# A change to a kernel

A Trainium2 kernel in Tile. Each change is traced through the code before it is run; then its result is given, and at the end why.

## The inputs

From the reference program:

~~~python
kernel_name = 'mk_seq_preln_d2_jaxref_r8_fac3f7'
~~~

The reference program's inputs, by name, type and shape:

~~~text
L0_attn_x: float32 [4, 1024, 128]
L0_attn_wq: float32 [128, 128]
L0_attn_bq: float32 [128]
L0_attn_wk: float32 [128, 128]
L0_attn_bk: float32 [128]
L0_attn_wv: float32 [128, 128]
L0_attn_bv: float32 [128]
L0_attn_wo: float32 [128, 128]
L0_attn_bo: float32 [128]
L0_attn_gamma: float32 [128]
L0_attn_beta: float32 [128]
L0_ffn_w1_w: float32 [512, 128]
L0_ffn_w1_s: float32 [512]
L0_ffn_w2_w: float32 [512, 128]
L0_ffn_w2_s: float32 [512]
L0_ffn_h1_w: float32 [512, 512]
L0_ffn_h1_s: float32 [512]
L0_ffn_h2_w: float32 [512, 512]
L0_ffn_h2_s: float32 [512]
L0_ffn_w3_w: float32 [128, 512]
L0_ffn_w3_s: float32 [128]
L1_attn_Wq: float32 [128, 128]
L1_attn_Wk: float32 [128, 128]
L1_attn_Wv: float32 [128, 128]
L1_attn_Wg: float32 [128, 128]
L1_attn_Wgk1: float32 [128, 16]
L1_attn_Wgk2: float32 [16, 128]
L1_attn_bgk2: float32 [128]
L1_attn_g_norm_w: float32 [16]
L1_attn_Wo: float32 [128, 128]
L1_ffn_W1: float32 [128, 32]
L1_ffn_b1: float32 [32]
L1_ffn_W2: float32 [32, 8]
L1_ffn_b2: float32 [8]
L1_ffn_Wa: float32 [8, 128, 512]
L1_ffn_Wb: float32 [8, 512, 128]
~~~

## The kernel

This version passes the check below. Parts that the changes do not touch are left out, as marked.

~~~python
import math
from collections import deque
from contextlib import ExitStack
import concourse.bass as bass
import concourse.tile as tile
from concourse import mybir
from concourse.masks import make_identity
F32 = mybir.dt.float32
F32R = mybir.dt.float32r
I32 = mybir.dt.int32
AF = mybir.ActivationFunctionType
ALU = mybir.AluOpType
AX = mybir.AxisListType
PSUM = bass.MemoryType.PSUM
P = 128
B, S, E = 4, 1024, 128
NT = B * S // P
TPB = S // P
EPS = 1e-5
class Block:
    def __init__(self, ctx: ExitStack, tc: tile.TileContext, ins, out):
        self.tc, self.nc, self.ins, self.out = tc, tc.nc, ins, out
        nc = self.nc
        self.const = ctx.enter_context(tc.tile_pool(name="const", bufs=1))
        self.xs = self.ctile([P, NT, E], "xs")
        self.ident = self.ctile([P, P], "ident")
        make_identity(nc, self.ident)
        self.mhalf = self.ctile([P, 16], "mhalf")
        nc.gpsimd.memset(self.mhalf, -0.5)
    def ctile(self, shape, name, dtype=F32):
        return self.const.tile(shape, dtype, name=name, tag=name)
    def load_x(self, x):
        src = x.rearrange("b s e -> (b s) e").rearrange("(n p) e -> p n e", p=P)
        h = TPB // 2
        for n in range(0, NT, h):
            self.nc.sync.dma_start(self.xs[:, n : n + h, :], src[:, n : n + h, :])
    def row_bcast(self, src, name):
        t = self.ctile([P, src.shape[0]], name)
        self.nc.sync.dma_start(t, src.partition_broadcast(P))
        return t
    def load(self, src, name):
        t = self.ctile(list(src.shape), name)
        self.nc.sync.dma_start(t, src)
        return t
    def load_later_weights(self):
        nc, ins = self.nc, self.ins
        self.ffn0_w, self.ffn0_s = {}, {}
        for name in ("w1", "w2", "h1", "h2", "w3"):
            w = ins[f"L0_ffn_{name}_w"]
            self.ffn0_w[name] = t = self.ctile([P, w.shape[0] // P, w.shape[1]], f"{name}_nat")
            nc.sync.dma_start(t, w.rearrange("(c p) i -> p c i", p=P))
            with nc.allow_non_contiguous_dma(reason="at most 512 words"):
                self.ffn0_s[name] = self.load(
                    ins[f"L0_ffn_{name}_s"].rearrange("(c p) -> p c", p=P), f"{name}_s"
                )
        self.gla_w = {
            name: self.load(ins[f"L1_attn_{name}"], f"g{name}")
            for name in ("Wq", "Wk", "Wv", "Wg", "Wgk1", "Wgk2")
        }
        heads = 8
        wo = ins["L1_attn_Wo"].rearrange("(h j) e -> j h e", h=heads)
        self.gla_w["Wo"] = t = self.ctile([P, E], "gWo")
        for j in range(wo.shape[0]):
            nc.sync.dma_start(t[j * heads : (j + 1) * heads, :], wo[j])
        self.gla_w["bgk2"] = self.load(ins["L1_attn_bgk2"].unsqueeze(1), "gbgk2")
        self.gla_w["g_norm_w"] = self.row_bcast(ins["L1_attn_g_norm_w"], "gg_norm_w")
        self.moe_w = {
            "W1": self.load(ins["L1_ffn_W1"], "mW1"),
            "b1": self.load(ins["L1_ffn_b1"].unsqueeze(1), "mb1"),
            "W2": self.load(ins["L1_ffn_W2"], "mW2"),
            "b2": self.row_bcast(ins["L1_ffn_b2"], "mb2"),
        }
    def norm_stats(self, pool, src, n):
        nc = self.nc
        st = pool.tile([P, n, 6], F32, name="ln_st", tag=f"ln_st{n}")
        mv = pool.tile([P, n, 2], F32, name="ln_mv", tag=f"ln_mv{n}")
        rs = pool.tile([P, n], F32, name="ln_rs", tag=f"ln_rs{n}")
        for i in range(n):
            nc.vector.bn_stats(st[:, i, :], src[:, i, :])
        for i in range(n):
            nc.vector.bn_aggr(mv[:, i, :], st[:, i, :])
        nc.vector.tensor_scalar(rs, mv[:, :, 1], EPS, None, ALU.add)
        nc.gpsimd.tensor_tensor(rs, rs, self.mhalf[:, :n], ALU.pow)
        return mv, rs
    def norm_apply(self, dst, src, mv, rs, i):
        self.nc.vector.tensor_scalar(
            dst, src, mv[:, i, 0:1], rs[:, i : i + 1], ALU.subtract, ALU.mult
        )
    def attention(self):
        tc, nc, ins, xs, ident = self.tc, self.nc, self.ins, self.xs, self.ident
        NC, D, T = 16, 8, 64
        NSET = 2
        NT2 = 4
        KH = 512
        scale = 1.0 / math.sqrt(D)
        with ExitStack() as ctx:
            cp = ctx.enter_context(tc.tile_pool(name="a_const", bufs=1))
            batchp = ctx.enter_context(tc.tile_pool(name="a_batch", bufs=2))
            work = ctx.enter_context(tc.tile_pool(name="a_work", bufs=2))
            expp = ctx.enter_context(tc.tile_pool(name="a_exp", bufs=5))
            ps_big = ctx.enter_context(tc.tile_pool(name="a_psb", bufs=3, space=PSUM))
            ps_acc = ctx.enter_context(tc.tile_pool(name="a_psa", bufs=1, space=PSUM))
            ps_misc = ctx.enter_context(tc.tile_pool(name="a_psm", bufs=1, space=PSUM))
            def ct(shape, name, dtype=F32):
                return cp.tile(shape, dtype, name=name, tag=name)
            wpad = {}
            for key in ("wq", "wk"):
                nat = ct([P, NC, D], f"{key}_nat")
                nc.sync.dma_start(nat, ins[f"L0_attn_{key}"].rearrange("i (c d) -> i c d", d=D))
                wp = ct([P, NC, 4, D], f"{key}_pad")
                nc.vector.tensor_copy(wp, nat.unsqueeze(2).to_broadcast([P, NC, 4, D]))
                wpad[key] = wp.rearrange("p c r d -> p c (r d)")
# ... lines 113 to 152 left out
            def misc():
                return ps_misc.tile([P, 512], F32, name="misc", tag="misc")
            def prepare(hf):
                bt = {}
                for key in ("q", "k"):
                    bt[key] = batchp.tile([P, NSET, NC, T], F32R, name=f"{key}{hf}", tag=key)
                bt["v"] = vaug[hf % 2]
                bt["xnb"] = batchp.tile([P, NT2, E], F32, name=f"xnb{hf}", tag="xnb")
                xn = batchp.tile([P, NT2, E], F32, name=f"xn{hf}", tag="xn", bufs=1)
                xnT = batchp.tile([P, NT2 * P], F32, name=f"xnT{hf}", tag="xnT", bufs=1)
                x_h = xs[:, hf * NT2 : (hf + 1) * NT2, :]
                got = {}
                def stats():
                    got["ln"] = self.norm_stats(work, x_h, NT2)
                def apply():
                    for n in range(NT2):
                        self.norm_apply(xn[:, n, :], x_h[:, n, :], *got["ln"], n)
                    nc.gpsimd.tensor_tensor(
                        bt["xnb"], xn, bo_b.unsqueeze(1).to_broadcast([P, NT2, E]), ALU.add
                    )
                def turn():
                    ps = misc()
                    for n in range(NT2):
                        nc.tensor.transpose(ps[:, n * P : (n + 1) * P], xn[:, n, :], ident)
                    nc.scalar.copy(xnT, ps)
                def project(key, c0):
# ... lines 179 to 190 left out
                    raw = work.tile([P, 4, NSET, T], F32, name="raw", tag="raw")
# ... lines 192 to 198 left out
                    hi = work.tile([P, 4, NSET, T], F32R, name="hi", tag="hi")
# ... lines 200 to 230 left out
            def maxima(s, bt, i):
                mTs[s] = mT = work.tile([P, NC * T], F32R, name="mT", tag="mT")
                qf = bt["q"][:, i].rearrange("p c t -> p (c t)")
                kf = bt["k"][:, i].rearrange("p c t -> p (c t)")
                nm = work.tile([P, 2, 8, 4], F32, name="nm", tag="nm")
                def step(n, jp):
                    ch, kh = n // 2, n % 2
                    ps = ps_big.tile([P, 2, KH], F32, name="mx", tag="big")
# ... lines 239 to 250 left out
                def place(h):
                    mp = mxpad[h]
                    def turn():
                        ps = misc()
                        for c in range(4):
                            nc.tensor.transpose(ps[:, c * P : (c + 1) * P], mp[:, c, :], ident)
                        nc.scalar.copy(mT[:, h * KH : (h + 1) * KH], ps)
                    sl = slice(4 * h, 4 * h + 4)
                    least = work.tile([P, 4, 4], F32, name="least", tag="least")
                    nc.vector.tensor_tensor(least, nm[:, 0, sl, :], nm[:, 1, sl, :], ALU.min)
                    hi = work.tile([P, 4, 4], F32R, name="mhi", tag="mhi")
# ... lines 262 to 274 left out
            def finish(hf, i, qh, oacc, ctok, xnb):
                got = {}
                def evacuate():
                    got["o"] = work.tile([P, KH], F32, name="o", tag="o", bufs=1)
                    nc.scalar.copy(got["o"], oacc)
                def normalize():
# ... lines 281 to 286 left out
                    rc = work.tile([P, 4, 4], F32, name="rc", tag="rc")
# ... lines 288 to 298 left out
                def project():
                    ps = misc()
                    for h in range(2):
                        nc.tensor.transpose(ps[:, h * P : (h + 1) * P], ctok[:, h, :], ident)
                    ctxT = work.tile([P, 2 * P], F32, name="ctxT", tag="ctxT")
                    nc.scalar.copy(ctxT, ps[:, : 2 * P])
                    got["cT"] = ctxT
                def output():
# ... lines 307 to 315 left out
                    y = work.tile([P, 2, E], F32, name="y", tag="y")
# ... lines 317 to 324 left out
                def residual():
                    y = got["y"]
                    z = work.tile([P, 2, E], F32, name="z", tag="z")
                    for h in range(2):
                        self.norm_apply(z[:, h, :], y[:, h, :], *got["ln"], h)
                    n0 = hf * NT2 + 2 * i
                    xt = xs[:, n0 : n0 + 2, :]
                    def row(t):
                        return t.unsqueeze(1).to_broadcast([P, 2, E])
                    nc.gpsimd.tensor_tensor(z, z, row(gamma_b), ALU.mult)
                    nc.gpsimd.tensor_tensor(z, z, row(beta_b), ALU.add)
                    nc.gpsimd.tensor_tensor(xt, xt, z, ALU.add)
# ... lines 337 to 340 left out
            def weighted(pend):
                for j in range(4):
                    nc.tensor.matmul(
                        pend["oacc"][32 * j : 32 * j + 32, :],
                        pend["v"][:, j, pend["ch"], :],
                        pend["p"][j // 2][:, j % 2, :],
                        start=pend["ch"] == 0,
                        stop=pend["ch"] == 7,
                    )
                if pend["ch"] == 7:
                    pend["finish"]()
# ... lines 352 to 357 left out
            LEAD = 10
            def all_maxima():
                for s, (hf, i) in enumerate(sets):
                    while i == 0 and ahead:
                        ahead.popleft()[1]()
                    yield from maxima(s, halves[hf], i)
# ... lines 364 to 374 left out
            def others():
                for queue in (after, ahead):
                    if queue:
                        banks, f = queue.popleft()
                        f()
                        if banks:
                            return
            pend = None
            for s, (hf, i) in enumerate(sets):
# ... lines 384 to 389 left out
                ctok = work.tile([P, 2, E], F32, name="ctok", tag="ctok")
                for qh in range(2):
                    oacc = ps_acc.tile([P, KH], F32, name="oacc", tag="oacc")
                    for ch in range(8):
                        mT = mTs[s]
                        pt = []
                        for jp in range(2):
                            ps = ps_big.tile([P, 2, KH], F32, name="sc", tag="big")
                            for jj in range(2):
                                rows = slice(32 * (2 * jp + jj), 32 * (2 * jp + jj) + 32)
                                nc.tensor.matmul(
# ... lines 401 to 403 left out
                                    start=True,
                                    stop=False,
                                )
                            for jj in range(2):
                                rows = slice(32 * (2 * jp + jj), 32 * (2 * jp + jj) + 32)
                                nc.tensor.matmul(
                                    ps[:, jj, :],
                                    ones[rows, :],
                                    mT[rows, qh * KH : (qh + 1) * KH],
                                    start=False,
                                    stop=True,
                                )
                            pr = expp.tile([P, 2, KH], F32, name="pr", tag="pr")
                            nc.scalar.activation(pr, ps, AF.Exp, scale=scale)
                            pt.append(pr)
                            next(follow, None)
                            if jp:
                                if pend:
                                    weighted(pend)
                            else:
                                others()
                        pend = dict(
                            oacc=oacc, v=cur["v"][:, 4 * i : 4 * i + 4], ch=ch, p=pt,
                            finish=(lambda a=(hf, i, qh, oacc, ctok, cur["xnb"]): finish(*a))
                            if ch == 7 else None,
                        )
            manual.__exit__(None, None, None)
            weighted(pend)
            while after:
                after.popleft()[1]()
    def turned_norm(self, pool, ps_pool, src, tag, n, keep=None):
        nc = self.nc
        mv, rs = self.norm_stats(pool, src, n)
        xn = keep
        if xn is None:
            xn = pool.tile([P, n, E], F32, name=f"{tag}n", tag=f"{tag}n")
        out = pool.tile([P, n * P], F32, name=f"{tag}T", tag=f"{tag}T")
        for h in range(0, n, 4):
            ps = ps_pool.tile([P, 512], F32, name=f"{tag}ps", tag="turn")
            for k in range(4):
                self.norm_apply(xn[:, h + k, :], src[:, h + k, :], mv, rs, h + k)
                nc.tensor.transpose(ps[:, k * P : (k + 1) * P], xn[:, h + k, :], self.ident)
            nc.vector.tensor_copy(out[:, h * P : (h + 4) * P], ps)
        return out
    def ffn0(self):
        tc, nc, xs, ident = self.tc, self.nc, self.xs, self.ident
        FC, TB = 4, 512
        w_nat = self.ffn0_w
        with ExitStack() as ctx:
            cp = ctx.enter_context(tc.tile_pool(name="f_const", bufs=1))
            work = ctx.enter_context(tc.tile_pool(name="f_work", bufs=2))
            ps_t = ctx.enter_context(tc.tile_pool(name="f_pst", bufs=2, space=PSUM))
            ps_m = ctx.enter_context(tc.tile_pool(name="f_psm", bufs=6, space=PSUM))
            wT = {}
            for name in ("w1", "w2", "h1", "h2", "w3"):
                nat = w_nat[name]
                oc_n, ic_n = nat.shape[1], nat.shape[2] // P
                t = cp.tile([P, ic_n, oc_n * P], F32, name=f"{name}T", tag=f"{name}T")
                for ic in range(ic_n):
                    ps = ps_t.tile([P, 512], F32, name="wps", tag="turn")
                    for oc in range(oc_n):
                        nc.tensor.transpose(
                            ps[:, oc * P : (oc + 1) * P], nat[:, oc, ic * P : (ic + 1) * P], ident
                        )
                    nc.any.tensor_copy(t[:, ic, :], ps[:, : oc_n * P])
                wT[name] = t
            sc = self.ffn0_s
            def linear(name, src, oc):
                ps = ps_m.tile([P, TB], F32, name="mm", tag="mm")
                n = wT[name].shape[1]
                for ic in range(n):
                    nc.tensor.matmul(
                        ps,
                        wT[name][:, ic, oc * P : (oc + 1) * P],
                        src[:, ic, :],
                        start=ic == 0,
                        stop=ic == n - 1,
                    )
                return ps
            def col(name, oc):
                return sc[name][:, oc : oc + 1]
            n_blocks = B * S // TB
            turned = self.turned_norm(work, ps_t, xs[:, 0:4, :], "f", 4)
            for blk in range(n_blocks):
                xT = turned.unsqueeze(1)
                h = work.tile([P, FC, TB], F32, name="h", tag="h")
                for oc in range(FC):
                    gate = linear("w1", xT, oc)
                    val = linear("w2", xT, oc)
                    sg = work.tile([P, TB], F32, name="sg", tag="sg")
                    nc.scalar.activation(sg, gate, AF.Silu, scale=col("w1", oc))
                    nc.vector.scalar_tensor_tensor(
                        h[:, oc, :], val, col("w2", oc), sg, ALU.mult, ALU.mult
                    )
                if blk + 1 < n_blocks:
                    n1 = 4 * (blk + 1)
                    turned = self.turned_norm(work, ps_t, xs[:, n1 : n1 + 4, :], "f", 4)
                for name in ("h1", "h2"):
                    g = work.tile([P, FC, TB], F32, name=f"g_{name}", tag=f"g_{name}")
                    for oc in range(FC):
                        ps = linear(name, h, oc)
                        nc.scalar.activation(g[:, oc, :], ps, AF.Gelu, scale=col(name, oc))
                    h = g
                ps = linear("w3", h, 0)
                yT = work.tile([P, TB], F32, name="yT", tag="yT")
                nc.vector.tensor_scalar(yT, ps, col("w3", 0), None, ALU.mult)
                self.add_turned(ps_t, yT, 4 * blk)
    def add_turned(self, ps_pool, yT, n0):
        nc = self.nc
        ps = ps_pool.tile([P, 512], F32, name="yps", tag="turn")
        for k in range(4):
            nc.tensor.transpose(ps[:, k * P : (k + 1) * P], yT[:, k * P : (k + 1) * P], self.ident)
        xt = self.xs[:, n0 : n0 + 4, :]
        nc.vector.tensor_tensor(xt, ps.rearrange("p (k e) -> p k e", k=4), xt, ALU.add)
    def gla(self):
        tc, nc, xs, ident = self.tc, self.nc, self.xs, self.ident
        H, HK, HV, GLR, HB = 8, 16, 16, 16, 512
        NH = S // HB
        with ExitStack() as ctx:
            cp = ctx.enter_context(tc.tile_pool(name="g_const", bufs=1))
            batchp = ctx.enter_context(tc.tile_pool(name="g_batch", bufs=2))
            work = ctx.enter_context(tc.tile_pool(name="g_work", bufs=2))
            ps_t = ctx.enter_context(tc.tile_pool(name="g_pst", bufs=2, space=PSUM))
            ps_v = ctx.enter_context(tc.tile_pool(name="g_psv", bufs=4, space=PSUM))
            ps_o = ctx.enter_context(tc.tile_pool(name="g_pso", bufs=1, space=PSUM))
            def ct(shape, name):
                return cp.tile(shape, F32, name=name, tag=name)
            nat = self.gla_w
            wgk1, wgk2, wo = nat["Wgk1"], nat["Wgk2"], nat["Wo"]
            bgk, gn_row = nat["bgk2"], nat["g_norm_w"]
            eps = ct([P, 1], "geps")
            nc.vector.memset(eps, EPS)
            wg = ct([P, HV, H], "gWg_p")
            nc.vector.tensor_copy(wg, nat["Wg"].rearrange("i (h j) -> i j h", h=H))
            wv_rep = ct([P, HV, H, HK], "gWv_rep")
            nc.vector.tensor_copy(
                wv_rep,
                nat["Wv"].rearrange("i (h j) -> i j h", h=H).unsqueeze(3)
                .to_broadcast([P, HV, H, HK]),
            )
            sel = ct([P, 4, 4, H], "gsel")
            nc.vector.memset(sel, 0.0)
            for a in range(4):
                nc.vector.tensor_reduce(
                    sel[:, a, a, :], ident.rearrange("p (h k) -> p h k", k=HK), AX.X, ALU.add
                )
            hmask = ct([P, H], "ghmask")
            nc.vector.tensor_reduce(
                hmask, ident.rearrange("p (j h) -> p h j", h=H), AX.X, ALU.add
            )
            mean = ct([P, HV, H], "gmean")
# ... lines 555 to 562 left out
            def bank(name):
                return ps_t.tile([P, HB], F32, name=name, tag="turn")
            def prepare(b):
                n0 = b * TPB
                xT = self.turned_norm(batchp, ps_t, xs[:, n0 : n0 + TPB, :], "g", TPB)
                qT = batchp.tile([P, S], F32, name="qT", tag="qT")
                kT = batchp.tile([P, S], F32, name="kT", tag="kT")
                dec = batchp.tile([P, S], F32, name="dec", tag="dec")
                low = work.tile([P, S], F32, name="low", tag="low", bufs=1)
                nc.scalar.preload_act_table_set("natural_log_exp_and_others")
                for hb in range(NH):
                    cols = slice(hb * HB, (hb + 1) * HB)
                    ps = bank("qps")
                    nc.tensor.matmul(ps, nat["Wq"], xT[:, cols], start=True, stop=True)
                    nc.scalar.mul(qT[:, cols], ps, HK ** -0.5)
                    ps = bank("kps")
                    nc.tensor.matmul(ps, nat["Wk"], xT[:, cols], start=True, stop=True)
                    nc.scalar.copy(kT[:, cols], ps)
                    ps = bank("lps")
                    nc.tensor.matmul(ps[:GLR], wgk1, xT[:, cols], start=True, stop=True)
                    lr = work.tile([GLR, HB], F32, name="lr", tag="lr")
                    nc.vector.tensor_copy(lr, ps[:GLR])
                    ps = bank("zps")
                    nc.tensor.matmul(ps, wgk2, lr, start=True, stop=True)
                    nc.vector.tensor_scalar(low[:, cols], ps, bgk, 0.0, ALU.add, ALU.min)
                    nc.scalar.activation(dec[:, cols], ps, AF.Abs, bias=bgk)
                nc.scalar.activation(dec, dec, AF.Exp, scale=-1.0)
                nc.scalar.activation(dec, dec, AF.Ln, bias=1.0)
                nc.gpsimd.tensor_tensor(low, low, dec, ALU.subtract)
                nc.scalar.activation(dec, low, AF.Exp, scale=1.0 / 16.0)
                return xT, qT, kT, dec
            cur = prepare(0)
            for b in range(B):
                xT, qT, kT, dec = cur
                acc = [ps_o.tile([P, HB], F32, name=f"acc{hb}", tag=f"acc{hb}") for hb in range(NH)]
                def gather(a, qhs):
                    for hb in range(NH):
                        for jq in range(4):
                            nc.tensor.matmul(
                                acc[hb][32 * jq : 32 * jq + 32, :],
                                sel[:, a].rearrange("p a h -> p (a h)"),
                                qhs[jq][:, hb * HB : (hb + 1) * HB],
                                start=a == 0,
                                stop=a == 3,
                            )
                pend = None
                for a in range(4):
                    qhs = []
                    for jq in range(4):
                        j = 4 * jq + a
                        kv = work.tile([P, S], F32, name="kv", tag="kv")
                        for hb in range(NH):
                            cols = slice(hb * HB, (hb + 1) * HB)
                            vr = ps_v.tile([P, HB], F32, name="vr", tag="vr")
# ... lines 617 to 624 left out
                        hs = work.tile([P, S], F32, name="hs", tag="hs")
                        nc.vector.tensor_tensor_scan(hs, dec, kv, 0.0, ALU.mult, ALU.add)
                        qh = work.tile([P, S], F32, name="qh", tag="qh", bufs=8)
# ... lines 628 to 632 left out
                if b + 1 < B:
                    cur = prepare(b + 1)
                gather(*pend)
                gated = work.tile([P, S], F32, name="gated", tag="gated")
                rms = work.tile([P, S], F32, name="rms", tag="rms", bufs=1)
                for hb in range(NH):
                    cols = slice(hb * HB, (hb + 1) * HB)
                    nc.scalar.activation(rms[:, cols], acc[hb], AF.Square)
                    ps = bank("ms")
                    nc.tensor.matmul(
                        ps, mean.rearrange("p j h -> p (j h)"), rms[:, cols], start=True, stop=True
                    )
                    nc.scalar.activation(rms[:, cols], ps, AF.Ln, bias=eps)
                nc.scalar.activation(rms, rms, AF.Exp, scale=-0.5)
                for hb in range(NH):
                    cols = slice(hb * HB, (hb + 1) * HB)
                    nc.vector.scalar_tensor_tensor(
                        gated[:, cols], acc[hb], gn, rms[:, cols], ALU.mult, ALU.mult
                    )
                    ps = bank("gps")
                    nc.tensor.matmul(
                        ps, wg.rearrange("p j h -> p (j h)"), xT[:, cols], start=True, stop=True
                    )
                    sg = work.tile([P, HB], F32, name="sg", tag="sg")
                    nc.scalar.activation(sg, ps, AF.Silu)
                    nc.gpsimd.tensor_tensor(gated[:, cols], gated[:, cols], sg, ALU.mult)
                    ps = bank("ops")
                    for k in range(4):
                        lo = hb * HB + k * P
                        nc.tensor.matmul(
                            ps[:, k * E : (k + 1) * E],
                            gated[:, lo : lo + P],
                            wo,
                            start=True,
                            stop=True,
                        )
                    n0 = b * TPB + 4 * hb
                    xt = xs[:, n0 : n0 + 4, :]
                    nc.vector.tensor_tensor(xt, ps.rearrange("p (k e) -> p k e", k=4), xt, ALU.add)
    def moe(self):
        tc, nc, ins, xs = self.tc, self.nc, self.ins, self.xs
        Z, K, RH, FF, FC, TB = 8, 3, 32, 512, 4, 512
        with ExitStack() as ctx:
            cp = ctx.enter_context(tc.tile_pool(name="m_const", bufs=1))
            batchp = ctx.enter_context(tc.tile_pool(name="m_batch", bufs=2))
            work = ctx.enter_context(tc.tile_pool(name="m_work", bufs=2))
            ps_t = ctx.enter_context(tc.tile_pool(name="m_pst", bufs=2, space=PSUM))
            ps_h = ctx.enter_context(tc.tile_pool(name="m_psh", bufs=4, space=PSUM))
            ps_z = ctx.enter_context(tc.tile_pool(name="m_psz", bufs=2, space=PSUM))
            def ct(shape, name, dtype=F32):
                return cp.tile(shape, dtype, name=name, tag=name)
            w1, b1, w2, b2 = (self.moe_w[k] for k in ("W1", "b1", "W2", "b2"))
            before = ct([P, Z, Z], "mbefore")
            nc.vector.memset(before, 0.0)
            zone = ct([P, Z], "mzone")
            rank_no = ct([P, K, Z], "mrank_no")
            for e in range(Z):
                if e:
                    nc.vector.memset(before[:, e, :e], 1.0)
                nc.vector.memset(zone[:, e : e + 1], float(e * P))
            for k in range(K):
                nc.vector.memset(rank_no[:, k, :], float(k))
            row_i = ct([P, 1], "mrow_i", I32)
            nc.gpsimd.iota(row_i, [[0, 1]], base=0, channel_multiplier=1)
            row_f = ct([P, 1], "mrow_f")
            nc.vector.tensor_copy(row_f, row_i)
            wa_rows = ins["L1_ffn_Wa"].rearrange("e d f -> (e d) f")
            wb_rows = ins["L1_ffn_Wb"].rearrange("e (p c) d -> (e p) (c d)", c=FC)
            def route(b, xT):
                pooled = work.tile([P, 1], F32, name="pooled", tag="pooled")
                nc.vector.tensor_reduce(pooled, xT, AX.X, ALU.add)
                ps = ps_t.tile([P, 512], F32, name="r1", tag="turn")
                nc.tensor.matmul(ps[:RH, 0:1], w1, pooled, start=True, stop=True)
                hid = work.tile([RH, 1], F32, name="hid", tag="hid")
                nc.scalar.activation(hid, ps[:RH, 0:1], AF.Tanh, bias=b1, scale=1.0 / S)
                hid_all = work.tile([RH, P], F32, name="hid_all", tag="hid_all")
                nc.vector.tensor_copy(hid_all, hid.to_broadcast([RH, P]))
                ps = ps_t.tile([P, 512], F32, name="r2", tag="turn")
                nc.tensor.matmul(ps[:, :Z], hid_all, w2, start=True, stop=True)
                lg = work.tile([P, Z], F32, name="lg", tag="lg")
                nc.vector.tensor_tensor(lg, ps[:, :Z], b2, ALU.add)
                nmax = work.tile([P, 1], F32, name="nmax", tag="nmax")
                nc.vector.tensor_reduce(nmax, lg, AX.X, ALU.max, negate=True)
                pr = work.tile([P, Z], F32, name="pr", tag="pr")
                nc.scalar.activation(pr, lg, AF.Exp, bias=nmax)
                tot = work.tile([P, 1], F32, name="tot", tag="tot")
# ... lines 719 to 723 left out
                gt = work.tile([P, Z, Z], F32, name="gt", tag="gt")
                eq = work.tile([P, Z, Z], F32, name="eq", tag="eq")
# ... lines 726 to 729 left out
                rank = work.tile([P, Z], F32, name="rank", tag="rank")
                nc.vector.tensor_reduce(rank, gt, AX.X, ALU.add)
                hot = work.tile([P, K, Z], F32, name="hot", tag="hot")
# ... lines 733 to 735 left out
                pick = work.tile([P, K, Z], F32, name="pick", tag="pick")
# ... lines 737 to 739 left out
                wt = work.tile([P, K], F32, name="wt", tag="wt")
# ... lines 741 to 747 left out
                at = work.tile([P, K], F32, name="at", tag="at")
                nc.vector.tensor_reduce(at, hot, AX.X, ALU.add)
                nc.vector.tensor_scalar(at, at, row_f, None, ALU.add)
                at_i = work.tile([P, K], I32, name="at_i", tag="at_i")
                nc.vector.tensor_copy(at_i, at)
                zones = []
                for k in range(K):
                    wa = batchp.tile([P, FF], F32, name=f"wa{k}", tag=f"wa{k}")
                    wb = batchp.tile([P, FC * E], F32, name=f"wb{k}", tag=f"wb{k}")
# ... lines 757 to 766 left out
            def prepare(b):
                x_b = xs[:, b * TPB : (b + 1) * TPB, :]
                xn = batchp.tile([P, TPB, E], F32, name="xn", tag="xn")
                xT = self.turned_norm(batchp, ps_t, x_b, "m", TPB, keep=xn)
                zones = route(b, xT)
                nc.gpsimd.tensor_tensor(x_b, x_b, xn, ALU.add)
                return xT, zones
            dst = self.out.rearrange("b s e -> (b s) e").rearrange("(n p) e -> p n e", p=P)
            cur = prepare(0)
            for b in range(B):
                xT, zones = cur
                for hb in range(S // TB):
                    zT = ps_z.tile([P, TB], F32, name="zT", tag="zT")
                    steps = [(k, fc) for k in range(K) for fc in range(FC)]
                    pend = []
                    def down():
                        n, g = pend.pop(0)
                        k, fc = steps[n]
                        nc.tensor.matmul(
                            zT,
                            zones[k][1][:, fc * E : (fc + 1) * E],
                            g,
                            start=n == 0,
                            stop=n == len(steps) - 1,
                        )
                    for n, (k, fc) in enumerate(steps):
                        ps = ps_h.tile([P, TB], F32, name="up", tag="up")
                        nc.tensor.matmul(
                            ps,
                            zones[k][0][:, fc, :],
                            xT[:, hb * TB : (hb + 1) * TB],
                            start=True,
                            stop=True,
                        )
                        g = work.tile([P, TB], F32, name="g", tag="g", bufs=4)
                        nc.scalar.activation(g, ps, AF.Gelu_apprx_tanh)
                        pend.append((n, g))
                        if len(pend) > 2:
                            down()
                    if hb == 0 and b + 1 < B:
                        cur = prepare(b + 1)
                    while pend:
                        down()
                    zS = work.tile([P, TB], F32, name="zS", tag="zS")
                    nc.vector.tensor_copy(zS, zT)
                    n0 = b * TPB + 4 * hb
                    self.add_turned(ps_t, zS, n0)
                    nc.sync.dma_start(dst[:, n0 : n0 + 4, :], xs[:, n0 : n0 + 4, :])
def tile_block(tc, ins, out):
    with ExitStack() as ctx:
        k = Block(ctx, tc, ins, out)
        k.load_x(ins["L0_attn_x"])
        k.attention()
        k.ffn0()
        k.gla()
        k.moe()
_INS = [
    "L0_attn_x", "L0_attn_wq", "L0_attn_bq", "L0_attn_wk", "L0_attn_bk", "L0_attn_wv",
    "L0_attn_bv", "L0_attn_wo", "L0_attn_bo", "L0_attn_gamma", "L0_attn_beta",
    "L0_ffn_w1_w", "L0_ffn_w1_s", "L0_ffn_w2_w", "L0_ffn_w2_s", "L0_ffn_h1_w", "L0_ffn_h1_s",
    "L0_ffn_h2_w", "L0_ffn_h2_s", "L0_ffn_w3_w", "L0_ffn_w3_s",
    "L1_attn_Wq", "L1_attn_Wk", "L1_attn_Wv", "L1_attn_Wg", "L1_attn_Wgk1", "L1_attn_Wgk2",
    "L1_attn_bgk2", "L1_attn_g_norm_w", "L1_attn_Wo",
    "L1_ffn_W1", "L1_ffn_b1", "L1_ffn_W2", "L1_ffn_b2", "L1_ffn_Wa", "L1_ffn_Wb",
]
def kernel(**inputs):
    import numpy as np
    import concourse.bacc as bacc
    from concourse.bass_utils import run_bass_kernel_spmd
    nc = bacc.Bacc("TRN2", target_bir_lowering=False, num_devices=1)
    arrays, args = {}, {}
    for name in _INS:
        a = np.ascontiguousarray(inputs[name])
        arrays[f"in_{name}"] = a
        args[name] = nc.dram_tensor(
            f"in_{name}", a.shape, mybir.dt.from_np(a.dtype), kind="ExternalInput"
        ).ap()
    out = nc.dram_tensor("out_0", (B, S, E), F32, kind="ExternalOutput").ap()
    with tile.TileContext(nc) as tc:
        tile_block(tc, args, out)
    r = run_bass_kernel_spmd(nc, [arrays], core_ids=[0])
    return r.results[0]["out_0"]
~~~

## The check

Each version is built for the chip and then run in the instruction-level simulator with its race detector on. The run must end, and the outputs must be finite and agree with the reference within bounds. A version can fail by a data race, a semaphore race, a deadlock, NaN or inf, wrong values, a read of memory that it has not written, or a refusal by the build. The simulator fills memory that was never written with NaN and refuses most reads of bytes that still belong to an earlier tile. Tile gives a tile its slot at its first write; tiles of one tag take their slots in the order in which the code first writes them, while other ready work may be reordered; a deadlock over slots is found when the kernel is built. The race detector takes semaphore waits and drains, with what follows from them, as order. Queue order serves between TensorE's matmuls and transposes, except in the row-tile case below; on another engine it does not order a compute instruction's write after an earlier compute instruction's read, whatever the distance. It also counts as data races, when nothing orders them, two engines on one PSUM bank and 32-partition quadrant, reads included; two matmuls from different row tiles of one tiling mode into one bank and quadrant; and two Pool instructions in which different Q7 cores both read or both write the same 16 partitions, the cores being counted from each operand's start partition. A wait on an engine's compute instruction covers its earlier compute instructions. Most reads of SBUF or PSUM bytes last written under another tensor's name are refused, padding included.

## Change 1, to the kernel above

~~~diff
--- before.py
+++ after.py
@@ -59,11 +59,13 @@
         }
         heads = 8
         wo = ins["L1_attn_Wo"].rearrange("(h j) e -> j h e", h=heads)
+        self.gla_w["Wo_nat"] = self.load(ins["L1_attn_Wo"], "gWo_nat")
         self.gla_w["Wo"] = t = self.ctile([P, E], "gWo")
         for j in range(wo.shape[0]):
             nc.sync.dma_start(t[j * heads : (j + 1) * heads, :], wo[j])
         self.gla_w["bgk2"] = self.load(ins["L1_attn_bgk2"].unsqueeze(1), "gbgk2")
         self.gla_w["g_norm_w"] = self.row_bcast(ins["L1_attn_g_norm_w"], "gg_norm_w")
+        self.mild = self.ctile([1, 1], "mild", I32)
         self.moe_w = {
             "W1": self.load(ins["L1_ffn_W1"], "mW1"),
             "b1": self.load(ins["L1_ffn_b1"].unsqueeze(1), "mb1"),
@@ -445,7 +447,7 @@
                 nc.tensor.transpose(ps[:, k * P : (k + 1) * P], xn[:, h + k, :], self.ident)
             nc.vector.tensor_copy(out[:, h * P : (h + 4) * P], ps)
         return out
-    def ffn0(self):
+    def ffn0(self, behind=None):
         tc, nc, xs, ident = self.tc, self.nc, self.xs, self.ident
         FC, TB = 4, 512
         w_nat = self.ffn0_w
@@ -508,6 +510,8 @@
                 yT = work.tile([P, TB], F32, name="yT", tag="yT")
                 nc.vector.tensor_scalar(yT, ps, col("w3", 0), None, ALU.mult)
                 self.add_turned(ps_t, yT, 4 * blk)
+                if behind and blk % 2:
+                    behind(blk // 2, ps_t)
     def add_turned(self, ps_pool, yT, n0):
         nc = self.nc
         ps = ps_pool.tile([P, 512], F32, name="yps", tag="turn")
@@ -669,6 +673,256 @@
                     n0 = b * TPB + 4 * hb
                     xt = xs[:, n0 : n0 + 4, :]
                     nc.vector.tensor_tensor(xt, ps.rearrange("p (k e) -> p k e", k=4), xt, ALU.add)
+    MILD = 60.0
+    C = 128
+    def gla_decay_setup(self, cp):
+        nc = self.nc
+        self.g_keep = cp.tile([P, S // self.C, self.C], F32, name="g_keep", tag="g_keep")
+        nc.gpsimd.memset(self.g_keep, 1.0)
+        nc.gpsimd.memset(self.g_keep[:, :, 0:1], 0.0)
+        self.g_xT = cp.tile([P, B, S], F32, name="g_xT", tag="g_xT")
+        self.g_sum = cp.tile([P, B, S], F32, name="g_sum", tag="g_sum")
+    def gla_decay(self, b, pool, ps_pool):
+        nc, GLR, HB = self.nc, 16, 512
+        nat = self.gla_w
+        bgk = nat["bgk2"]
+        xT = self.g_xT[:, b]
+        src = self.xs[:, b * TPB : (b + 1) * TPB, :]
+        low = pool.tile([P, S], F32, name="low", tag="low", bufs=1)
+        dec = pool.tile([P, S], F32, name="dec", tag="dec", bufs=1)
+        for hb in range(S // HB):
+            cols = slice(hb * HB, (hb + 1) * HB)
+            mv, rs = self.norm_stats(pool, src[:, 4 * hb : 4 * hb + 4, :], 4)
+            xn = pool.tile([P, 4, E], F32, name="dn", tag="dn")
+            ps = ps_pool.tile([P, HB], F32, name="dps", tag="turn")
+            for k in range(4):
+                self.norm_apply(xn[:, k, :], src[:, 4 * hb + k, :], mv, rs, k)
+                nc.tensor.transpose(ps[:, k * P : (k + 1) * P], xn[:, k, :], self.ident)
+            nc.vector.tensor_copy(xT[:, cols], ps)
+            ps = ps_pool.tile([P, HB], F32, name="lps", tag="turn")
+            nc.tensor.matmul(ps[:GLR], nat["Wgk1"], xT[:, cols], start=True, stop=True)
+            lr = pool.tile([GLR, HB], F32, name="lr", tag="lr")
+            nc.vector.tensor_copy(lr, ps[:GLR])
+            ps = ps_pool.tile([P, HB], F32, name="zps", tag="turn")
+            nc.tensor.matmul(ps, nat["Wgk2"], lr, start=True, stop=True)
+            nc.vector.tensor_scalar(low[:, cols], ps, bgk, 0.0, ALU.add, ALU.min)
+            nc.scalar.activation(dec[:, cols], ps, AF.Abs, bias=bgk)
+        nc.scalar.activation(dec, dec, AF.Exp, scale=-1.0)
+        nc.scalar.activation(dec, dec, AF.Ln, bias=1.0)
+        nc.gpsimd.tensor_tensor(low, low, dec, ALU.subtract)
+        nc.vector.tensor_tensor_scan(
+            self.g_sum[:, b], self.g_keep.rearrange("p c t -> p (c t)"), low, 0.0, ALU.mult, ALU.add
+        )
+    def gla_flag(self, pool, ps_pool):
+        nc = self.nc
+        ends = self.g_sum.rearrange("p b (c t) -> p b c t", t=self.C)[:, :, :, self.C - 1]
+        least = pool.tile([P, 1], F32, name="gleast", tag="gleast")
+        nc.vector.tensor_reduce(least, ends, AX.XY, ALU.min)
+        ps = ps_pool.tile([P, 512], F32, name="fps", tag="turn")
+        nc.tensor.matmul(ps[0:1, :P], least, self.ident, start=True, stop=True)
+        all_least = pool.tile([1, 1], F32, name="gall", tag="gall")
+        nc.vector.tensor_reduce(all_least, ps[0:1, :P], AX.X, ALU.min)
+        nc.vector.tensor_scalar(self.mild, all_least, -16.0 * self.MILD, None, ALU.is_ge)
+    def gla_chunked(self):
+        tc, nc, xs, ident = self.tc, self.nc, self.xs, self.ident
+        H, HK, HV, HB, C = 8, 16, 16, 512, self.C
+        NH, NCH, PC = S // HB, S // C, HB // C
+        with ExitStack() as ctx:
+            cp = ctx.enter_context(tc.tile_pool(name="c_const", bufs=1))
+            batchp = ctx.enter_context(tc.tile_pool(name="c_batch", bufs=2))
+            work = ctx.enter_context(tc.tile_pool(name="c_work", bufs=2))
+            ps_t = ctx.enter_context(tc.tile_pool(name="c_pst", bufs=2, space=PSUM))
+            ps_a = ctx.enter_context(tc.tile_pool(name="c_psa", bufs=2, space=PSUM))
+            ps_o = ctx.enter_context(tc.tile_pool(name="c_pso", bufs=2, space=PSUM))
+            def ct(shape, name):
+                return cp.tile(shape, F32, name=name, tag=name)
+            nat = self.gla_w
+            eps = ct([P, 1], "ceps")
+            nc.vector.memset(eps, EPS)
+            hmask = ct([P, H], "chmask")
+            nc.vector.tensor_reduce(
+                hmask, ident.rearrange("p (h k) -> p h k", k=HK), AX.X, ALU.add
+            )
+            own = ct([P, H, HV], "cown")
+            nc.vector.tensor_copy(own, hmask.unsqueeze(2).to_broadcast([P, H, HV]))
+            mean = ct([P, P], "cmean")
+            nc.vector.tensor_scalar(
+                mean, own.rearrange("p h j -> p (h j)"), 1.0 / HV, None, ALU.mult
+            )
+            parity = ct([P, 2], "cparity")
+            nc.vector.tensor_reduce(
+                parity, hmask.rearrange("p (a b) -> p b a", b=2), AX.X, ALU.add
+            )
+            seen = ct([P, C], "cseen")
+            nc.vector.memset(seen, 1.0)
+            nc.gpsimd.affine_select(
+                out=seen, in_=seen, pattern=[[1, C]], compare_op=ALU.is_ge, fill=0.0,
+                base=0, channel_multiplier=-1,
+            )
+            jm = ct([P, HV], "cjm")
+            nc.vector.tensor_reduce(jm, ident.rearrange("p (h j) -> p j h", h=H), AX.X, ALU.add)
+            nc.vector.tensor_tensor(jm, jm, nat["g_norm_w"], ALU.mult)
+            gn = ct([P, 1], "cgn")
+            nc.vector.tensor_reduce(gn, jm, AX.X, ALU.add)
+            vpads = [ct([P, NCH, 4, 2, 2 * HV], f"cvpad{i}") for i in range(2)]
+            for t in vpads:
+                nc.gpsimd.memset(t, 0.0)
+            def bank(name):
+                return ps_t.tile([P, HB], F32, name=name, tag="turn")
+            nc.scalar.preload_act_table_set("natural_log_exp_and_others")
+            def prepare(b):
+                xT, g = self.g_xT[:, b], self.g_sum[:, b]
+                grow = batchp.tile([P, S], F32, name="grow", tag="grow")
+                nc.scalar.activation(grow, g, AF.Exp, scale=1.0 / 16.0)
+                shrink = batchp.tile([P, S], F32, name="shrink", tag="shrink", bufs=1)
+                nc.scalar.activation(shrink, g, AF.Exp, scale=-1.0 / 16.0)
+                qg = batchp.tile([P, S], F32, name="qg", tag="qg")
+                kg = batchp.tile([P, S], F32, name="kg", tag="kg")
+                q2 = batchp.tile([P, NCH, 2, C], F32, name="q2", tag="q2")
+                ktok = batchp.tile([P, NCH, P], F32, name="ktok", tag="ktok")
+                vp = vpads[b % 2]
+                for hb in range(NH):
+                    cols = slice(hb * HB, (hb + 1) * HB)
+                    ps = bank("qps")
+                    nc.tensor.matmul(ps, nat["Wq"], xT[:, cols], start=True, stop=True)
+                    nc.vector.scalar_tensor_tensor(
+                        qg[:, cols], ps, HK ** -0.5, grow[:, cols], ALU.mult, ALU.mult
+                    )
+                    ps = bank("kps")
+                    nc.tensor.matmul(ps, nat["Wk"], xT[:, cols], start=True, stop=True)
+                    nc.vector.tensor_tensor(kg[:, cols], ps, shrink[:, cols], ALU.mult)
+                    for par in range(2):
+                        nc.scalar.mul(
+                            q2[:, PC * hb : PC * hb + PC, par, :],
+                            qg[:, cols].rearrange("p (c t) -> p c t", t=C),
+                            parity[:, par : par + 1],
+                        )
+                    ps = bank("vps")
+                    for c in range(PC):
+                        lo = hb * HB + c * C
+                        nc.tensor.matmul(
+                            ps[:, c * P : (c + 1) * P], xT[:, lo : lo + C], nat["Wv"],
+                            start=True, stop=True,
+                        )
+                    pv = ps.rearrange("p (c a b j) -> p c a b j", c=PC, a=4, b=2)
+                    for par in range(2):
+                        nc.scalar.copy(
+                            vp[:, PC * hb : PC * hb + PC, :, par, par * HV : (par + 1) * HV],
+                            pv[:, :, :, par, :],
+                        )
+                    ps = bank("tps")
+                    for c in range(PC):
+                        lo = hb * HB + c * C
+                        nc.tensor.transpose(ps[:, c * P : (c + 1) * P], kg[:, lo : lo + C], ident)
+                    nc.scalar.copy(
+                        ktok[:, PC * hb : PC * hb + PC, :],
+                        ps.rearrange("p (c n) -> p c n", c=PC),
+                    )
+                return xT, grow, qg, kg, q2, ktok, vp
+            def scores(cur, ch):
+                xT, grow, qg, kg, q2, ktok, vp = cur
+                ps = ps_a.tile([P, 4, 2, C], F32, name="att", tag="att")
+                for hp in (0, 2, 1, 3):
+                    rows = slice(32 * hp, 32 * hp + 32)
+                    nc.tensor.matmul(
+                        ps[:, hp].rearrange("p b t -> p (b t)"),
+                        kg[rows, ch * C : (ch + 1) * C],
+                        q2[rows, ch].rearrange("p b t -> p (b t)"),
+                        start=True,
+                        stop=True,
+                    )
+                att = work.tile([P, H, C], F32, name="att_s", tag="att_s", bufs=3)
+                nc.vector.tensor_tensor(
+                    att,
+                    ps.rearrange("p a b t -> p (a b) t"),
+                    seen.unsqueeze(1).to_broadcast([P, H, C]),
+                    ALU.mult,
+                )
+                return att
+            cur = prepare(0)
+            for b in range(B):
+                xT, grow, qg, kg, q2, ktok, vp = cur
+                state = None
+                att = scores(cur, 0)
+                for hb in range(NH):
+                    acc = ps_o.tile([P, HB], F32, name="acc", tag="acc")
+                    for c in range(PC):
+                        ch = PC * hb + c
+                        att_next = scores(cur, ch + 1) if ch + 1 < NCH else None
+                        out = acc[:, c * C : (c + 1) * C]
+                        if ch + 1 < NCH:
+                            ps = bank("wps")
+                            nc.tensor.matmul(
+                                ps[:, :P],
+                                ktok[:, ch],
+                                vp[:, ch].rearrange("p a b (d j) -> p a (b d) j", j=HV)[:, :, ::3],
+                                start=True,
+                                stop=True,
+                            )
+                        if state is not None:
+                            nc.tensor.matmul(
+                                out, state, qg[:, ch * C : (ch + 1) * C], start=True, stop=False
+                            )
+                        for par in range(2):
+                            for hp in range(4):
+                                nc.tensor.matmul(
+                                    out[32 * hp : 32 * hp + 32],
+                                    vp[:, ch, hp, par, :],
+                                    att[:, 2 * hp + par, :],
+                                    start=state is None and par == 0,
+                                    stop=par == 1,
+                                )
+                        if ch + 1 < NCH:
+                            end = grow[:, ch * C + C - 1 : ch * C + C]
+                            new = work.tile([P, P], F32, name="state", tag="state", bufs=3)
+                            if state is None:
+                                nc.vector.scalar_tensor_tensor(
+                                    new, ps[:, :P], end, own.rearrange("p h j -> p (h j)"),
+                                    ALU.mult, ALU.mult,
+                                )
+                            else:
+                                add = work.tile([P, P], F32, name="add", tag="add")
+                                nc.vector.scalar_tensor_tensor(
+                                    add, ps[:, :P], end, own.rearrange("p h j -> p (h j)"),
+                                    ALU.mult, ALU.mult,
+                                )
+                                nc.vector.scalar_tensor_tensor(
+                                    new, state, end, add, ALU.mult, ALU.add
+                                )
+                            state = new
+                        att = att_next
+                    if hb == 0 and b + 1 < B:
+                        cur_next = prepare(b + 1)
+                    cols = slice(hb * HB, (hb + 1) * HB)
+                    sq = work.tile([P, HB], F32, name="sq", tag="sq")
+                    nc.scalar.activation(sq, acc, AF.Square)
+                    ps = bank("ms")
+                    nc.tensor.matmul(ps, mean, sq, start=True, stop=True)
+                    nc.scalar.activation(sq, ps, AF.Ln, bias=eps)
+                    gps = bank("gps")
+                    nc.tensor.matmul(gps, nat["Wg"], xT[:, cols], start=True, stop=True)
+                    sg = work.tile([P, HB], F32, name="sg", tag="sg")
+                    nc.scalar.activation(sg, gps, AF.Exp, scale=-1.0)
+                    nc.scalar.activation(sg, sg, AF.Ln, bias=1.0)
+                    nc.vector.scalar_tensor_tensor(sg, sq, 0.5, sg, ALU.mult, ALU.add)
+                    nc.scalar.activation(sg, sg, AF.Exp, scale=-1.0)
+                    gated = work.tile([P, HB], F32, name="gated", tag="gated")
+                    nc.vector.scalar_tensor_tensor(gated, acc, gn, sg, ALU.mult, ALU.mult)
+                    nc.vector.tensor_tensor(gated, gated, gps, ALU.mult)
+                    ps = bank("ops")
+                    for k in range(4):
+                        nc.tensor.matmul(
+                            ps[:, k * E : (k + 1) * E],
+                            gated[:, k * P : (k + 1) * P],
+                            nat["Wo_nat"],
+                            start=True,
+                            stop=True,
+                        )
+                    n0 = b * TPB + 4 * hb
+                    xt = xs[:, n0 : n0 + 4, :]
+                    nc.vector.tensor_tensor(xt, ps.rearrange("p (k e) -> p k e", k=4), xt, ALU.add)
+                if b + 1 < B:
+                    cur = cur_next
     def moe(self):
         tc, nc, ins, xs = self.tc, self.nc, self.ins, self.xs
         Z, K, RH, FF, FC, TB = 8, 3, 32, 512, 4, 512
@@ -817,9 +1071,24 @@
         k = Block(ctx, tc, ins, out)
         k.load_x(ins["L0_attn_x"])
         k.attention()
-        k.ffn0()
-        k.gla()
-        k.moe()
+        with ExitStack() as decay:
+            cp = decay.enter_context(tc.tile_pool(name="d_const", bufs=1))
+            k.gla_decay_setup(cp)
+            with ExitStack() as front:
+                pool = front.enter_context(tc.tile_pool(name="d_work", bufs=2))
+                k.ffn0(lambda b, ps: k.gla_decay(b, pool, ps))
+                ps = front.enter_context(tc.tile_pool(name="d_ps", bufs=1, space=PSUM))
+                k.gla_flag(pool, ps)
+            mild = tc.nc.values_load(
+                k.mild,
+                skip_runtime_bounds_check_because="it is the result of a comparison: 0 or 1",
+            )
+            with tc.If(mild > 0) as cmp:
+                k.gla_chunked()
+                k.moe()
+            with cmp.Else():
+                k.gla()
+                k.moe()
 _INS = [
     "L0_attn_x", "L0_attn_wq", "L0_attn_bq", "L0_attn_wk", "L0_attn_bk", "L0_attn_wv",
     "L0_attn_bv", "L0_attn_wo", "L0_attn_bo", "L0_attn_gamma", "L0_attn_beta",
~~~

### Trace

1. Hunks in order.
- `load_later_weights`: adds const tiles `gWo_nat` [128,128] (DMA) and `mild` [1,1] I32.
- `ffn0(behind)`: after each odd `blk`, calls `behind(blk // 2, ps_t)`.
- `gla_decay_setup`, `gla_decay`, `gla_flag`: SBUF tiles `g_keep`, `g_xT`, `g_sum`, tags `low`, `dec`, `dn`, `lr`; PSUM tag `turn` of `f_pst`, and of the new pool `d_ps`.
- `gla_chunked`: pools `c_*`; PSUM tags `turn` (2 bufs), `att` (2 bufs), `acc` (2 bufs).
- `tile_block`: `values_load(k.mild)`, `tc.If(mild > 0)` with `gla_chunked`+`moe`, `Else` with `gla`+`moe`.

2. Space. PSUM during `ffn0`: `f_pst` 2 + `f_psm` 6 = 8 banks; `gla_decay` reuses `turn`; `d_ps` opens after `ffn0` returns. In `gla_chunked`: `turn` 2, `att` [P,4,2,128] fp32 = 4096 B = 2 banks × 2 = 4, `acc` 2: 8 banks. SBUF per partition in `ffn0`: `d_const` 4+16+16 = 36 KiB, `d_work` about 17, `f_const` 22, `f_work` about 65, const about 44: near 184 of 208 KiB. In the `If` branch: const 44, `d_const` 36, `c_const` about 18, `c_batch` 52, `c_work` about 27: near 177. Both fit.

3. `gla_decay`, reads of `xs`. For `blk` = 1, b = 0 reads tiles 0..7, written by `add_turned` at `n0` = 0 and 4. For `blk` = 7, b = 3 reads tiles 24..31, last written at `n0` = 28 just before the call. `g_xT[:, b]` and `g_sum[:, b]` are written whole for b = 0..3 before `gla_flag` reads `ends`. `mild` is written by the `is_ge` instruction before `values_load`. The `zps` tile is read by VectorE and ScalarE; Tile serialises two engines on one bank of one tile.

4. Which branch runs? `low` is logsigmoid(z), and `g_keep` resets the scan every 128 tokens. For z near 0 a chunk sum is 128 × (−0.69) ≈ −89, against the threshold −960. The input values are left out; unless the mean log-gate is below −7.5, `mild` = 1 and `gla_chunked` runs. `shrink` is then at most e^60, finite in fp32.

5. Constant setup. The two `g_keep` memsets both start at partition 0, so each Q7 core writes its own 16 partitions. The same holds for `vpads`. `seen[s,t]` = 1 for t − s ≥ 0, the causal mask with keys on partitions. `vp` slots `par*HV` are overwritten each batch, and the other halves stay 0.

6. `scores`: which banks do the four matmuls hit? `ps` is [P,4,2,128] fp32, and `ps[:, hp]` covers 1024 B at offset `hp` × 1024:
- hp 0: bytes 0..1023, bank A
- hp 1: bytes 1024..2047, bank A
- hp 2: bytes 2048..3071, bank B
- hp 3: bytes 3072..4095, bank B

The operands are `kg[rows, ...]` and `q2[rows, ch]` with `rows = slice(32 * hp, 32 * hp + 32)`. K = 32, so hp 0..3 are row tiles at 0, 32, 64 and 96. M = 128, so each output spans all four quadrants.

7. Do different row tiles share a bank? Issue order is `(0, 2, 1, 3)`: A (row 0), B (row 64), A (row 32), B (row 96). hp 0 and hp 1 write bank A from different row tiles of one tiling mode; hp 2 and hp 3 do the same in bank B. The Trainium skill, page "PSUM — Partial Sum Buffer", states that different row tiles cannot access one bank at the same time and that software must synchronise them; disjoint columns do not help.

8. Does anything order hp 0 before hp 1? Between them stands only the hp 2 matmul, with no wait or drain written. All four write disjoint byte ranges of one tile, and Tile gives two TensorE instructions on one bank queue order only. The check does not accept queue order across row tiles. The waits these matmuls carry are on the writers of `kg` (VectorE) and `q2` (ScalarE) in `prepare` and on the slot's release; none follows the hp 0 matmul of the same call. The Trainium skill, page "TensorE: Matmul & The Clock Gate", reports row-tiled matmuls starting about 4 ns apart and running together, so the one matmul in between leaves hp 0 in flight when hp 1 starts. The reordering gives no separation. The pair is unordered at the first call, `att = scores(cur, 0)` for b = 0.

9. Comparison with the existing row tiling in `attention`. There `ps` is [P,2,512] fp32 and `ps[:, jj, :]` is a full 2 KiB bank, so row tile `2*jp + jj` owns its bank and the second matmul into it uses the same rows. The new `att` layout puts two row tiles in each bank, which that code avoids.

10. Accumulation in `acc`. ch 0: par 0 matmuls have `start=True`, each on quadrant hp, and par 1 accumulates. ch 1: the `state` matmul with `start=True` clears the bank's bits and writes columns 128..255; the eight that follow add. Columns 0..127 are already complete and keep their data. These are K = 128 column tiles on disjoint quadrants. ch 4 opens a new `acc` with `state` set; ch 7 skips `wps` and the state update. The sums are sound.

11. State update. `[:, :, ::3]` picks (b,d) = (0,0) and (1,1), the filled halves, giving 4×2×16 = 128 columns in head order. The merge of `b` (step 32) and `d` (step 16) is contiguous. `new = state*end + (K^T V)*end*own` matches the chunk recurrence. Gating is `acc*gn*exp(-(0.5*ln(ms+eps) + ln(1+e^-g)))*g`, which is RMS norm times silu(g).

12. Slots. `turn`: `gps` stays live until `gated*gps`; `ops` takes the slot of `ms`, whose reader `Ln` precedes it. `att_s` has two live of 3, `state` two of 3. `prepare(b+1)` uses second slots of the 2-buf tags, and `shrink` (1 buf) is released inside `prepare(b)`. No cycle appears.

13. Build. `affine_select`, `values_load` and the strided 3-D moving operand are new; the Trainium skill does not say whether the builder takes each form. The printed lines show no operand on an illegal engine or memory: GpSimd touches SBUF only, and each VectorE instruction has at most one PSUM input. `moe` and `values` are partly left out.

14. Weighing. The row-tile conflict of steps 6 to 8 does not depend on the schedule and is met at the first `scores` call whenever the `If` branch runs, which step 4 makes likely. A build refusal would come earlier but is only possible, with no printed line establishing it. If the `Else` branch ran, the old path would execute and pass. The forecast is a data race on bank A of the `att` tile between the hp 0 and hp 1 matmuls.

Verdict before the run: it fails with a data race (chance of passing: 12 in 100).

### Result

The version failed with a data race.

~~~text
PsumBankConflict: PSUM bank conflict (core 0): PE WRITE(att_11465) and the earlier PE WRITE(att_11465) both use PSUM bank 4, partitions 0-31, and nothing orders them: the earlier instruction is PE instruction #6134 and engine PE is only synchronized with PE instructions through #6123. PSUM collision: two Tensor Engine matmuls from different row tiles (stationary operands at SBUF partitions 0 and 32, tiling mode 32x128) write the same PSUM bank quadrant (partitions 0-127 and 0-127) without ordering. The PE array runs different row tiles of one tiling mode concurrently; on trn2 this is NRT error 1004 (PSUM_COLLISION) at 4 or more fp32 columns per matmul and silently wrong sums at 1-2 columns.
Prior Instruction I-11466 :  PE Matmult out=[dt.float32@att_11465_set:[[1024, 128], [1, 256]]] in=[dt.float32@q2_11413_set+256:[[2048, 32], [1, 256]], dt.float32@kg_11412_set+128:[[1024, 32], [1, 128]]] start_tensor_calc=True stop_tensor_calc=True tile_size=(32, 128) tile_position=(0, 0) 
Current Instruction I-11468 :  PE Matmult out=[dt.float32@att_11465_set+256:[[1024, 128], [1, 256]]] in=[dt.float32@q2_11413_set+65792:[[2048, 32], [1, 256]], dt.float32@kg_11412_set+32896:[[1024, 32], [1, 128]]] start_tensor_calc=True stop_tensor_calc=True tile_size=(32, 128) tile_position=(32, 0) 
~~~

## Trying a fix

Steps 6 to 8 found it: in bank 4, `att_11465` is written by PE #6134 at row tile 0 and, at offset +256, by the matmul at row tile 32, with PE synchronized only through #6123. Each `hp` needs its own bank; four one-bank tiles fit the four `att` banks.

~~~diff
--- before.py
+++ after.py
@@ -733,5 +733,5 @@
             work = ctx.enter_context(tc.tile_pool(name="c_work", bufs=2))
             ps_t = ctx.enter_context(tc.tile_pool(name="c_pst", bufs=2, space=PSUM))
-            ps_a = ctx.enter_context(tc.tile_pool(name="c_psa", bufs=2, space=PSUM))
+            ps_a = ctx.enter_context(tc.tile_pool(name="c_psa", bufs=4, space=PSUM))
             ps_o = ctx.enter_context(tc.tile_pool(name="c_pso", bufs=2, space=PSUM))
             def ct(shape, name):
@@ -822,9 +822,10 @@
             def scores(cur, ch):
                 xT, grow, qg, kg, q2, ktok, vp = cur
-                ps = ps_a.tile([P, 4, 2, C], F32, name="att", tag="att")
+                att = work.tile([P, H, C], F32, name="att_s", tag="att_s", bufs=3)
                 for hp in (0, 2, 1, 3):
                     rows = slice(32 * hp, 32 * hp + 32)
+                    ps = ps_a.tile([P, 2, C], F32, name="att", tag="att")
                     nc.tensor.matmul(
-                        ps[:, hp].rearrange("p b t -> p (b t)"),
+                        ps.rearrange("p b t -> p (b t)"),
                         kg[rows, ch * C : (ch + 1) * C],
                         q2[rows, ch].rearrange("p b t -> p (b t)"),
@@ -832,11 +833,10 @@
                         stop=True,
                     )
-                att = work.tile([P, H, C], F32, name="att_s", tag="att_s", bufs=3)
-                nc.vector.tensor_tensor(
-                    att,
-                    ps.rearrange("p a b t -> p (a b) t"),
-                    seen.unsqueeze(1).to_broadcast([P, H, C]),
-                    ALU.mult,
-                )
+                    nc.vector.tensor_tensor(
+                        att[:, 2 * hp : 2 * hp + 2, :],
+                        ps,
+                        seen.unsqueeze(1).to_broadcast([P, 2, C]),
+                        ALU.mult,
+                    )
                 return att
             cur = prepare(0)
~~~

Live `att` tiles never share a bank, and reuse of a slot waits for the VectorE read that followed its last matmul, so both row tiles are ordered. PSUM stays at 2 + 4 + 2 = 8 banks. The four masked products fill all eight heads of `att_s`. Each slot frees after its own read, so no cycle is expected. The main risk is a later fault in `gla_chunked` that the first one hid, or wrong values there. Chance of passing: 86 in 100.

The patched version passed the check.

The run confirms that one bank per row tile ends the race and that the kernel builds; the patched version was not run on a chip. It cures the fault. The same four banks now hold one call of `scores` instead of two, so the next call's matmuls wait, bank by bank, for VectorE reads of the current one, and the mask takes four instructions instead of one. The printed code shows no other place to mend.

## Why change 1 failed

The deciding rule comes from the message and from the Trainium skill, page "PSUM — Partial Sum Buffer": different row tiles may not access one bank at once, and software must order them. Both give error 1004 at 4 or more fp32 columns, so a chip would be harmed at 256 columns (not run). The new code had no earlier form; the scores in `attention` were protected because `ps[:, jj, :]` is one bank per row tile.

The trace in hindsight. Steps 6 to 8 decided it, with the right banks and row tiles. Step 14 is false in "met at the first `scores` call": the reported pair has ch = 1 (`kg+128`, `q2+256`), so it comes from `scores(cur, ch + 1)` with ch = 0. Step 8's "unordered at the first call" is therefore not shown; why ch = 0 went unreported is not printed, so step 14's "does not depend on the schedule" is not shown either. Step 4 guessed at the inputs, and the message confirms that `gla_chunked` ran. Step 9 rested partly on left-out operand lines. The build doubts of step 13 are settled, as the kernel built. The trace named no second fault, and the patched version passed with none showing.

To carry over. When a change adds matmuls whose operands are 32-partition slices (row tiles) writing one PSUM tile, compute each output's byte range. Where two different row tiles of one tiling mode write the same 2 KiB bank and quadrant, give each its own bank, for example, or order the second after the first's completion with a wait or an explicit drain. Queue order, or another matmul issued between them, is not such a wait.
